# A four-layer transformer stack with cross-attention, expert and quantized sublayers

A Trainium2 kernel in raw Bass, and a series of changes to it. Each change is traced through the code, then its result is given.

The kernel keeps the activations `X`, their transposed normalised form `XT` and the transposed context `CT` in SBUF, and runs eight sublayers over them in order. Each function under `stage` takes its own semaphores, emits blocks of per-engine code, and ends with `K.nc.all_engine_barrier()`. In `cross_attention` GpSimd copies one batch of context into `ctb`, TensorE projects queries, keys and values into the PSUM banks `pj`, ScalarE copies them to `qk` and `v`, and the softmax runs per head through `sc`, `tp` and `ob`. Counting semaphores such as `ctb_ready`, `pj_done` and `pj_read` order the engines, with thresholds computed from the batch and head indices. The context has `DC = 192` rows, so its second 128-partition tile carries only `HALF_C = 64` rows.

## The inputs

The reference program's inputs, by name, type and shape:

~~~text
x: float32 [8, 256, 256]
ctx_768: float32 [8, 256, 192]
L0_xattn_Wv: float32 [128, 256]
L0_xattn_bv: float32 [128]
L0_xattn_Wt: float32 [128, 192]
L0_xattn_bt: float32 [128]
L0_ffn_shared_up: float32 [2, 128, 256]
L0_ffn_shared_down: float32 [2, 256, 128]
L0_ffn_routed_up: float32 [16, 128, 256]
L0_ffn_routed_down: float32 [16, 256, 128]
L0_ffn_router_w: float32 [16, 256]
L1_xattn_Wq: float32 [256, 1024]
L1_xattn_Wk: float32 [192, 1024]
L1_xattn_Wv: float32 [192, 1024]
L1_xattn_Wo: float32 [1024, 256]
L1_xattn_bo: float32 [256]
L1_ffn_w_gate: float32 [1024, 256]
L1_ffn_w_up: float32 [1024, 256]
L1_ffn_w_down: float32 [256, 1024]
L2_xattn_Wq: float32 [256, 512]
L2_xattn_Wk: float32 [192, 512]
L2_xattn_Wv: float32 [192, 512]
L2_xattn_Wo: float32 [512, 256]
L2_xattn_bo: float32 [256]
L2_ffn_Wv: float32 [256, 256]
L2_ffn_bv: float32 [256]
L2_ffn_Wg: float32 [8, 256]
L2_ffn_bg: float32 [8]
L2_ffn_Wp: float32 [8, 8, 256]
L2_ffn_alpha: float32 []
L2_ffn_g_r: float32 [8]
L2_ffn_b_r: float32 [8]
L2_ffn_g_c: float32 [8]
L2_ffn_b_c: float32 [8]
L2_ffn_W1: float32 [8, 32, 256]
L2_ffn_b1: float32 [8, 32]
L2_ffn_W2: float32 [8, 256, 32]
L2_ffn_b2: float32 [8, 256]
L3_xattn_W_d2v: float32 [256, 192]
L3_xattn_b_d2v: float32 [256]
L3_xattn_W_img: float32 [256, 256]
L3_xattn_b_img: float32 [256]
L3_xattn_W_txt: float32 [256, 256]
L3_xattn_b_txt: float32 [256]
L3_xattn_W_att0: float32 [128, 256]
L3_xattn_b_att0: float32 [128]
L3_xattn_W_att1: float32 [128, 256]
L3_xattn_b_att1: float32 [128]
L3_xattn_W_f1: float32 [1024, 512]
L3_xattn_b_f1: float32 [1024]
L3_xattn_W_f2: float32 [256, 1024]
L3_xattn_b_f2: float32 [256]
L3_ffn_Wr: float32 [256, 8]
L3_ffn_br: float32 [8]
L3_ffn_W1: float32 [8, 256, 1024]
L3_ffn_b1: float32 [8, 1024]
L3_ffn_W2: float32 [8, 1024, 256]
L3_ffn_b2: float32 [8, 256]
~~~

## The kernel

This version passes the check below. Parts that the changes do not touch are left out, as marked.

~~~python
import concourse.bass as bass
from concourse import mybir
from concourse.alu_op_type import AluOpType as ALU
from contextlib import ExitStack
from functools import wraps
from types import SimpleNamespace
F32 = mybir.dt.float32
BF16 = mybir.dt.bfloat16
ACT = mybir.ActivationFunctionType
AX = mybir.AxisListType.X
ds = bass.ds
P = 128
D = 256
KD = D // P
DC = 192
B, S = 8, 256
T = B * S
NT = T // P
CH = 512
NC = T // CH
TPC = CH // P
HALF_C = DC - P
LN_EPS = 1e-5
COS_EPS = 1e-8
ROUND = 12582912.0
NEG = -1.0e30
class Order:
    def __init__(self, sem):
        self.sem, self.n, self.loop = sem, 0, None
    def begin(self, index, per_trip):
        self.loop = (index, per_trip, self.n)
    def end(self, trips):
        index, per_trip, base = self.loop
        assert self.n - base == per_trip, (self.n - base, per_trip)
        self.n, self.loop = base + trips * per_trip, None
    def mark(self, ins):
        self.n += 1
        return ins.then_inc(self.sem, 1)
    def wait(self, eng):
        eng.wait_ge(self.sem, self.n if self.loop is None else self.loop[0] * self.loop[1] + self.n)
    def step(self, eng, ins):
        self.mark(ins)
        self.wait(eng)
def stage(emit):
    @wraps(emit)
    def scoped(K):
        taken = []
        def take(name):
            taken.append(K.nc.alloc_semaphore(name=name))
            return taken[-1]
        outer, K.sem = K.sem, take
        emit(K)
        K.sem = outer
        K.nc.clear_and_free_semaphores(taken)
        K.nc.all_engine_barrier()
    return scoped
def load_rows(eng, dst, src, sem):
    rows = src.shape[0]
    full = rows // P
    eng.dma_start(dst[:, 0:full, :], src[0:full * P, :].rearrange("(k p) n -> p k n", p=P)).then_inc(sem, 16)
    if rows % P:
        eng.dma_start(dst[0:rows % P, full, :], src[full * P:rows, :]).then_inc(sem, 16)
        return 32
    return 16
def start(K):
    nc, a = K.nc, K.a
    loaded, id0 = K.sem("start_loaded"), K.sem("start_ident")
    with nc.Block() as block:
        @block.sync
        def _(sp):
            sp.dma_start(K.X[:], a["x"].rearrange("b (h p) d -> p (b h) d", p=P)).then_inc(loaded, 16)
            n = 16 + load_rows(sp, K.CT, a["ctxT"], loaded)
            sp.wait_ge(loaded, n)
        @block.gpsimd
        def _(pool):
            pool.memset(K.ident[:], 0.0).then_inc(id0, 1)
            pool.memset(K.ones[:], 1.0)
            pool.memset(K.round[:], ROUND)
            pool.wait_ge(id0, 1)
            pool.affine_select(out=K.ident[:], in_=K.ident[:], compare_op=ALU.not_equal, fill=1.0, base=0,
                               pattern=[[-1, P]], channel_multiplier=1).then_inc(id0, 1)
            pool.wait_ge(id0, 2)
            pool.tensor_copy(K.identb[:], K.ident[:])
def finish(K):
    stored = K.sem("stored")
    with K.nc.Block() as block:
        @block.sync
        def _(sp):
            sp.dma_start(K.a["out"].rearrange("b (h p) d -> p (b h) d", p=P), K.X[:]).then_inc(stored, 16)
            sp.wait_ge(stored, 16)
def layernorm(K, name, load=None, quant=None):
    nc, X, XT = K.nc, K.X, K.XT
    with ExitStack() as ctx:
        def sb(n, shape, dt=F32):
            return ctx.enter_context(nc.sbuf_tensor(f"{name}_{n}", shape, dt))
        G = TPC
# ... lines 97 to 110 left out
        with nc.Block() as block:
            if load:
                @block.sync
                def _(sp):
                    load(sp)
            @block.vector
            def _(dve):
                o = K.dve_order
# ... lines 119 to 132 left out
                with dve.Fori(0, NT // G) as g:
                    if quant:
                        o.begin(g, 8)
                        dve.wait_ge(xn_ready, G * (g + 1))
                        o.step(dve, dve.tensor_reduce(amax[:], xn[:], AX, ALU.max, apply_absolute_value=True))
                        o.step(dve, dve.tensor_scalar(amax[:], amax[:], 1e-5, 1.0 / 127.0, ALU.max, ALU.mult))
                        o.mark(dve.tensor_copy(inv127[:, ds(g * G, G)], amax[:]))
# ... lines 140 to 151 left out
            def _(act):
                act.wait_ge(coef_ok, 1)
                act.activation(std, var, ACT.Sqrt).then_inc(std_ok, 1)
                act.wait_ge(coef_ok, 2)
                with act.Fori(0, NT // G) as g:
                    act.wait_ge(q_ready, g) if quant else act.wait_ge(t_done, KD * g)
                    for j in range(G):
                        act.activation(xn[:, j, :], X[:, ds(g * G + j, 1), :], ACT.Identity,
                                       bias=nmr[:, ds(g * G + j, 1)], scale=rstd[:, ds(g * G + j, 1)]).then_inc(xn_ready, 1)
                    if quant:
                        for k in range(KD):
                            act.wait_ge(t_done, KD * g + k + 1)
                            act.activation(XQT[:, k, ds(g * CH, CH)], K.bank[k][:, 0:CH // 2].bitcast(BF16), ACT.Copy).then_inc(t_read, 1)
            @block.tensor
            def _(pe):
                src, ident = (xq, K.identb) if quant else (xn, K.ident)
                with pe.Fori(0, NT // G) as g:
                    if quant:
                        pe.wait_ge(q_ready, g + 1)
                    else:
                        pe.wait_ge(xn_ready, G * (g + 1))
                    pe.wait_ge(t_read, KD * g)
                    for k in range(KD):
                        out = K.bank[k][:, 0:CH // 2].bitcast(BF16) if quant else K.bank[k][:]
                        for j in range(G):
                            last = pe.transpose(out[:, j * P:(j + 1) * P], src[:, j, k * P:(k + 1) * P], ident[:])
                        last.then_inc(t_done, 1)
@stage
def l0_cosine(K):
    nc, a, X, XT, CT, bank = K.nc, K.a, K.X, K.XT, K.CT, K.bank
    HV = 128
    with ExitStack() as ctx:
        def sb(n, shape, dt=F32):
            return ctx.enter_context(nc.sbuf_tensor("l0x_" + n, shape, dt))
# ... lines 186 to 198 left out
        with nc.Block() as block:
            @block.tensor
            def _(pe):
                with pe.Fori(0, NC) as c:
# ... lines 203 to 206 left out
                    pe.matmul(bank[1][:], wt[0:HALF_C, 1, :], CT[0:HALF_C, 1, ds(c * CH, CH)], start=False,
                              stop=True).then_inc(proj, 1)
                    pe.wait_ge(sides, 4 * c + 4)
                    for s in range(2):
# ... lines 211 to 225 left out
            def _(act):
                with act.Fori(0, NC) as c:
                    act.wait_ge(proj, c + 1)
                    act.wait_ge(dots, c)
                    act.activation(sq[:, 0, :], bank[0][:], ACT.Square, bias=bv[:]).then_inc(sides, 1)
                    act.activation(sq[:, 1, :], bank[1][:], ACT.Square, bias=bt[:]).then_inc(sides, 1)
                    act.activation(vT[:], bank[0][:], ACT.Identity, bias=bv[:]).then_inc(sides, 1)
                    act.activation(tT[:], bank[1][:], ACT.Identity, bias=bt[:]).then_inc(sides, 1)
                    act.wait_ge(norms, c + 1)
                    act.activation(norm[:], bank[2][:, 0:2 * TPC], ACT.Sqrt).then_inc(roots, 1)
# ... lines 236 to 268 left out
def router(K, name, E, k, w, bias, gates, over_all):
    nc, XT, bank = K.nc, K.XT, K.bank
    with ExitStack() as ctx:
        def sb(n, shape, dt=F32):
            return ctx.enter_context(nc.sbuf_tensor(f"{name}_{n}", shape, dt))
        W = E + 8 - k
# ... lines 275 to 277 left out
        with nc.Block() as block:
            @block.tensor
            def _(pe):
                with pe.Fori(0, NC) as c:
                    pe.wait_ge(cp, c)
                    for kk in range(KD):
                        last = pe.matmul(bank[0][0:E, :], w[:, kk, :], XT[:, kk, ds(c * CH, CH)], start=kk == 0, stop=kk == 1)
                    last.then_inc(lg, 1)
                pe.wait_ge(cp, NC)
                for t in range(NT):
                    last = pe.transpose(bank[1][:, t * E:(t + 1) * E], lT[:, t * P:(t + 1) * P], K.ident[0:E, 0:E])
                last.then_inc(tr, 1)
            @block.scalar
            def _(act):
                with act.Fori(0, NC) as c:
                    act.wait_ge(lg, c + 1)
                    if bias is None:
                        act.activation(lT[:, ds(c * CH, CH)], bank[0][0:E, :], ACT.Copy).then_inc(cp, 1)
                    else:
                        act.activation(lT[:, ds(c * CH, CH)], bank[0][0:E, :], ACT.Identity, bias=bias).then_inc(cp, 1)
                act.wait_ge(sh, 1)
                act.activation(ex[:], ex[:], ACT.Exp).then_inc(xp, 1)
# ... lines 300 to 322 left out
def experts(K, name, E, HT, up, down, b1, func, gates):
    nc, X, XT, bank = K.nc, K.X, K.XT, K.bank
    H = HT * P
    small = HT == 1
    NP = 2 if small else 1
    UB = 2 if small else 4
    YB = bank[4:8]
    with ExitStack() as ctx:
        def sb(n, shape, dt=F32):
            return ctx.enter_context(nc.sbuf_tensor(f"{name}_{n}", shape, dt))
# ... lines 333 to 344 left out
        with nc.Block() as block:
            @block.sync
            def _(sp):
                def load(e, s):
                    sp.dma_start(wu[s][:], up[ds(e, 1), :, :].rearrange("e (k p) n -> p (e k) n", p=P)).then_inc(loaded[s], 16)
                    sp.dma_start(wd[s][:], down[ds(e, 1), :, :].rearrange("e (k p) n -> p (e k) n", p=P)).then_inc(loaded[s], 16)
                for s in range(2):
                    load(s, s)
                with sp.Fori(0, E // 2 - 1) as pair:
                    for s in range(2):
                        sp.wait_ge(y_done, 2 * NC * (pair * 2 + s + 1) + 2 * (NP - 1))
                        load(pair * 2 + 2 + s, s)
# ... lines 357 to 383 left out
            def _(act):
                act.sem_inc(h_done, UB)
                with act.Fori(0, E // 2) as pair:
                    for s in range(2):
                        def chunk(c, par):
                            n = (pair * 2 + s) * NC + c
                            act.wait_ge(y_done, 2 * n)
                            for m in range(HT):
                                b = par if small else m % UB
                                act.wait_ge(up_done, n * HT + m + 1)
                                bias = {} if b1 is None else {"bias": b1(m, pair * 2 + s)}
                                act.activation(h[:, par, m, :], bank[b][:], func, **bias).then_inc(h_done, 1)
                        chunks(act, chunk)
            @block.vector
            def _(dve):
                dve.sem_inc(added, TPC * NP)
                with dve.Fori(0, E // 2) as pair:
                    for s in range(2):
                        def chunk(c, par):
                            n = (pair * 2 + s) * NC + c
                            dve.wait_ge(added, (n + NP) * TPC)
                            for half in range(2):
                                dve.wait_ge(y_done, 2 * (n + NP - 1) + half + 1)
                                for i in range(2):
                                    t = c * TPC + half * 2 + i
                                    xt = X[:, ds(t, 1), :].rearrange("p a d -> p (a d)")
                                    dve.scalar_tensor_tensor(xt, YB[par * 2 + half][:, i * D:(i + 1) * D], gates(t, pair * 2 + s), xt,
                                                             ALU.mult, ALU.add).then_inc(added, 1)
                        chunks(dve, chunk)
@stage
def l0_ffn(K):
    nc, a = K.nc, K.a
    E, NS = 16, 2
    with ExitStack() as ctx:
        w = ctx.enter_context(nc.sbuf_tensor("l0f_wr", [P, KD, E], F32))
        gates = ctx.enter_context(nc.sbuf_tensor("l0f_gates", [P, NT, NS + E], F32))
        loaded = K.sem("l0f_loaded")
        def load(sp):
            load_rows(sp, w, a["L0_ffn_router_wT"], loaded)
            sp.wait_ge(loaded, 16)
        layernorm(K, "ln0f", load)
        with nc.Block() as block:
            @block.gpsimd
            def _(pool):
                pool.memset(gates[:, :, 0:NS], 1.0)
        router(K, "l0r", E, 4, w, None, gates[:, :, NS:NS + E], True)
        experts(K, "l0e", NS + E, 1, a["L0_ffn_upT"], a["L0_ffn_downT"], None, ACT.Gelu,
                lambda t, e: gates[:, ds(t, 1), ds(e, 1)].rearrange("p a e -> p (a e)"))
def cross_attention(K, name, H, wq_d, wk_d, wv_d, wo_d, bo_d):
    nc, a, X, XT, CT, bank = K.nc, K.a, K.X, K.XT, K.CT, K.bank
    DH = 64
    HP, G, QT = H // 2, H // 8, S // P
    Q = HP + 2 * G
    R = 2 * G + 1
    sc, tp, ob, pj = bank[0:2], bank[2:4], bank[4:6], bank[6:8]
    with ExitStack() as ctx:
        def sb(n, shape, dt=F32):
            return ctx.enter_context(nc.sbuf_tensor(f"{name}_{n}", shape, dt))
        wq, wk, wv = sb("wq", [P, KD, H * DH]), sb("wk", [P, 2, H * DH]), sb("wv", [P, 2, H * DH])
        wo, bo = sb("wo", [P, HP, D]), sb("bo", [P, D])
        ctb = sb("ctb", [P, 2, S])
        qk = sb("qk", [P, HP, 2 * S])
        v = sb("v", [P, 2, H * DH])
        nmax = sb("nmax", [P, 2, QT])
        pr = sb("pr", [P, 2, QT, S])
        pt = sb("pt", [P, 2, 2 * S])
        sums, rsum = sb("sums", [P, QT, H]), sb("rsum", [P, QT, 8])
        o, oT, tmp = sb("o", [P, QT, H * DH]), sb("oT", [P, QT, HP, P]), sb("tmp", [P, QT, D])
        loaded = K.sem(name + "_loaded")
        def load(sp):
            n = load_rows(sp, wq, wq_d, loaded) + load_rows(sp, wk, wk_d, loaded) + load_rows(sp, wv, wv_d, loaded)
            n += load_rows(sp, wo, wo_d, loaded)
            sp.dma_start(bo[:], bo_d.rearrange("(a n) -> a n", a=1).partition_broadcast(P)).then_inc(loaded, 16)
            sp.wait_ge(loaded, n + 16)
        layernorm(K, name + "_ln", load)
        ctb_ready, pj_done, pj_read = (K.sem(f"{name}_{x}") for x in ("ctb", "pjdone", "pjread"))
        s_done, max_done, exp_done, t_done, pt_ready, pv_done = (
            K.sem(f"{name}_{x}") for x in ("sdone", "maxdone", "expdone", "tdone", "ptready", "pvdone"))
        o_ready = [K.sem(f"{name}_oready{q}") for q in range(QT)]
        o_read = [K.sem(f"{name}_oread{q}") for q in range(QT)]
        rs_done = K.sem(name + "_rsdone")
        EC, RC = 2, G - 1
        def schedule(eng, qkp, vp, main, drain, tail, order=None, per_trip=0):
            qkp(0)
            vp(0)
            with eng.Fori(0, B - 1) as b:
                if order:
                    order.begin(b, per_trip)
                main(b), qkp(b + 1), drain(b), vp(b + 1), tail(b)
                if order:
                    order.end(B - 1)
            main(B - 1), drain(B - 1), tail(B - 1)
        def nothing(b):
            pass
        with nc.Block() as block:
            @block.gpsimd
            def _(pool):
                def copy_context(b):
                    pool.wait_ge(pj_done, Q * b)
                    pool.tensor_copy(ctb[:, 0, :], CT[:, 0, ds(b * S, S)]).then_inc(ctb_ready, 1)
                    pool.tensor_copy(ctb[0:HALF_C, 1, :], CT[0:HALF_C, 1, ds(b * S, S)]).then_inc(ctb_ready, 1)
                with pool.Fori(0, B) as b:
                    copy_context(b)
            @block.tensor
            def _(pe):
                def qk_products(b):
                    pe.wait_ge(ctb_ready, 2 * (b + 1))
                    for p in range(HP):
                        pe.wait_ge(pj_read, b * Q + p)
                        t, w = pj[p % 2], slice(p * P, (p + 1) * P)
                        for k in range(KD):
                            pe.matmul(t[:, 0:S], wq[:, k, w], XT[:, k, ds(b * S, S)], start=k == 0, stop=k == KD - 1)
                        pe.matmul(t[:, S:2 * S], wk[:, 0, w], ctb[:, 0, :], start=True, stop=False)
                        pe.matmul(t[:, S:2 * S], wk[0:HALF_C, 1, w], ctb[0:HALF_C, 1, :], start=False, stop=True).then_inc(pj_done, 1)
                def v_products(b):
                    for u in range(2 * G):
                        kt, g = u % 2, u // 2
                        n = HP + u
                        pe.wait_ge(pj_read, b * Q + n)
                        t, w = pj[n % 2], slice(g * CH, (g + 1) * CH)
                        pe.matmul(t[:], ctb[:, 0, kt * P:(kt + 1) * P], wv[:, 0, w], start=True, stop=False)
                        pe.matmul(t[:], ctb[0:HALF_C, 1, kt * P:(kt + 1) * P], wv[0:HALF_C, 1, w], start=False,
                                  stop=True).then_inc(pj_done, 1)
                def scores(b, h):
                    n = b * H + h
                    pe.wait_ge(pj_read, b * Q + h // 2 + 2)
                    pe.wait_ge(exp_done, 2 * n)
                    r = slice((h % 2) * DH, (h % 2 + 1) * DH)
                    for q in range(QT):
                        last = pe.matmul(sc[h % 2][:, q * S:(q + 1) * S], qk[r, h // 2, q * P:(q + 1) * P],
                                         qk[r, h // 2, S:2 * S], start=True, stop=True)
                    last.then_inc(s_done, 1)
                def turn(b, h):
                    n = b * H + h
                    pe.wait_ge(exp_done, 2 * (n + 1) + EC)
                    pe.wait_ge(pt_ready, n)
                    for kt in range(2):
                        for q in range(QT):
                            c = (kt * QT + q) * P
                            last = pe.transpose(tp[h % 2][:, c:c + P], pr[:, h % 2, q, kt * P:(kt + 1) * P], K.ident[:])
                    last.then_inc(t_done, 1)
                def values(b, h):
                    n = b * H + h
                    g = h // 8
                    pe.wait_ge(pt_ready, n + 2)
                    if h == 0:
                        pe.wait_ge(pj_read, (b + 1) * Q + 1)
                    for q in range(QT):
                        if h % 8 == 0:
                            pe.wait_ge(o_read[q], b * R + g)
                        for kt in range(2):
                            c = (kt * QT + q) * P
                            last = pe.matmul(ob[q][:, (h % 8) * DH:(h % 8 + 1) * DH], pt[:, h % 2, c:c + P],
                                             v[:, kt, h * DH:(h + 1) * DH], start=kt == 0, stop=kt == 1)
                    last.then_inc(pv_done, 1)
                def main(b):
# ... lines 540 to 549 left out
                def tail(b):
                    for g in range(G):
                        for q in range(QT):
                            pe.wait_ge(o_read[q], b * R + G + g)
                            for i in range(4):
                                last = pe.transpose(ob[q][:, i * P:(i + 1) * P], o[:, q, (g * 4 + i) * P:(g * 4 + i + 1) * P], K.ident[:])
                            last.then_inc(o_ready[q], 1)
                    for q in range(QT):
                        pe.wait_ge(o_read[q], b * R + 2 * G)
                        for p in range(HP):
                            last = pe.matmul(ob[q][:, 0:D], oT[:, q, p, :], wo[:, p, :], start=p == 0, stop=p == HP - 1)
                        last.then_inc(o_ready[q], 1)
                schedule(pe, qk_products, v_products, main, drain, tail)
            @block.scalar
            def _(act):
                act.sem_inc(pj_read, 1)
                act.sem_inc(exp_done, EC)
                def copy_qk(b):
                    act.wait_ge(s_done, H * b)
                    for p in range(HP):
                        act.wait_ge(pj_done, b * Q + p + 1)
                        act.activation(qk[:, p, 0:S], pj[p % 2][:, 0:S], ACT.Copy, scale=DH ** -0.5)
                        act.activation(qk[:, p, S:2 * S], pj[p % 2][:, S:2 * S], ACT.Copy).then_inc(pj_read, 1)
                def copy_v(b):
                    act.wait_ge(pv_done, H * b + 1)
                    for u in range(2 * G):
                        n = HP + u
                        act.wait_ge(pj_done, b * Q + n + 1)
                        act.activation(v[:, u % 2, (u // 2) * CH:(u // 2 + 1) * CH], pj[n % 2][:], ACT.Copy).then_inc(pj_read, 1)
                def main(b):
                    for h in range(H):
                        n = b * H + h
                        act.wait_ge(max_done, n + 1)
                        act.wait_ge(t_done, n)
                        if h % 8 == 0:
                            act.wait_ge(rs_done, b * G + h // 8)
                        for q in range(QT):
                            act.activation(pr[:, h % 2, q, :], sc[h % 2][:, q * S:(q + 1) * S], ACT.Exp, bias=nmax[:, h % 2, q:q + 1],
                                           accum_out=sums[:, q, h:h + 1]).then_inc(exp_done, 1)
                schedule(act, copy_qk, copy_v, main, nothing, nothing)
            @block.vector
            def _(dve):
                order = K.dve_order
                dve.sem_inc(pt_ready, 1)
                dve.sem_inc(t_done, 1)
                dve.sem_inc(pv_done, 1)
                if RC:
                    dve.sem_inc(rs_done, RC)
                def maximum(b, h):
                    n = b * H + h
                    dve.wait_ge(s_done, n + 1)
                    dve.wait_ge(exp_done, 2 * n)
                    dve.tensor_reduce(nmax[:, h % 2, :], sc[h % 2][:].rearrange("p (q s) -> p q s", q=QT), AX, ALU.max,
                                      negate=True).then_inc(max_done, 1)
                def copy_turned(b, h):
                    n = b * H + h
# ... lines 606 to 608 left out
                def normalise(b, g):
                    dve.wait_ge(pv_done, b * H + 8 * (g + 1) + 1)
                    dve.wait_ge(o_read[QT - 1], b * R + g)
                    dve.reciprocal(rsum[:], sums[:, :, g * 8:(g + 1) * 8]).then_inc(rs_done, 1)
                    dve.wait_ge(rs_done, b * G + g + 1 + RC)
                    for q in range(QT):
                        dve.tensor_tensor(o[:, q, g * CH:(g + 1) * CH].rearrange("p (h d) -> p h d", d=DH),
                                          ob[q][:].rearrange("p (h d) -> p h d", d=DH),
                                          rsum[:, q, :].unsqueeze(2).to_broadcast([P, 8, DH]), ALU.mult).then_inc(o_read[q], 1)
                def main(b):
                    for h in range(H):
# ... lines 620 to 624 left out
                def drain(b):
                    copy_turned(b, H - 1)
                    normalise(b, G - 1)
# ... lines 628 to 640 left out
def l1_xattn(K):
    a = K.a
    cross_attention(K, "l1x", 16, a["L1_xattn_Wq"], a["L1_xattn_Wk"], a["L1_xattn_Wv"], a["L1_xattn_Wo"], a["L1_xattn_bo"])
def l2_xattn(K):
    a = K.a
    cross_attention(K, "l2x", 8, a["L2_xattn_Wq"], a["L2_xattn_Wk"], a["L2_xattn_Wv"], a["L2_xattn_Wo"], a["L2_xattn_bo"])
def ternary(K, name, weights, ones_bank=None):
    nc = K.nc
    with ExitStack() as ctx:
        n_w = len(weights)
        asum = ctx.enter_context(nc.sbuf_tensor(name + "_asum", [P, n_w], F32))
        thr = ctx.enter_context(nc.sbuf_tensor(name + "_thr", [P, 2, n_w], F32))
        below = [ctx.enter_context(nc.sbuf_tensor(f"{name}_below{i}", list(w.shape), BF16)) for i, (w, _, _, _) in enumerate(weights)]
        summed, total, ready = K.sem(name + "_summed"), K.sem(name + "_total"), K.sem(name + "_thr")
        loaded = [K.sem(f"{name}_loaded{i}") for i in range(n_w)]
        with nc.Block() as block:
            @block.sync
            def _(sp):
                for i, (w, src, _, _) in enumerate(weights):
                    load_rows(sp, w, src, loaded[i])
            @block.vector
            def _(dve):
                o = K.dve_order
                o.step(dve, dve.memset(asum[:], 0.0))
                for i, (w, src, _, _) in enumerate(weights):
                    rows = src.shape[0]
                    dve.wait_ge(loaded[i], 16 * (1 + (rows % P > 0)))
                    if rows % P == 0:
                        o.mark(dve.tensor_reduce(asum[:, i:i + 1], w[:].rearrange("p k n -> p (k n)"), AX, ALU.add, apply_absolute_value=True))
                    else:
                        o.step(dve, dve.tensor_reduce(asum[:, i:i + 1], w[:, 0, :], AX, ALU.add, apply_absolute_value=True))
                        o.step(dve, dve.tensor_reduce(thr[0:rows - P, 0, i:i + 1], w[0:rows - P, 1, :], AX, ALU.add, apply_absolute_value=True))
                        o.mark(dve.tensor_tensor(asum[0:rows - P, i:i + 1], asum[0:rows - P, i:i + 1], thr[0:rows - P, 0, i:i + 1], ALU.add))
                o.wait(dve)
# ... lines 675 to 694 left out
            def _(pe):
                pe.wait_ge(summed, 1)
                pe.matmul(K.bank[0][:, 0:n_w], K.ones[:], asum[:], start=True, stop=True).then_inc(total, 1)
def row_parts(rows):
    full = rows // P
# ... lines 700 to 702 left out
def l1_ffn(K):
    nc, a, X, bank = K.nc, K.a, K.X, K.bank
    N = 1024
    KN = N // P
    with ExitStack() as ctx:
        def sb(n, shape, dt=F32):
            return ctx.enter_context(nc.sbuf_tensor("l1f_" + n, shape, dt))
# ... lines 710 to 712 left out
        with ExitStack() as wctx:
            wg, wu, wd = (wctx.enter_context(nc.sbuf_tensor("l1f_" + n, s, F32)) for n, s in
# ... lines 715 to 725 left out
        with nc.Block() as block:
# ... lines 727 to 755 left out
            def _(act):
                act.wait_ge(scl_ok, 2)
                with act.Fori(0, NT) as t:
                    act.wait_ge(gate_done, t + 1)
                    act.wait_ge(h_ok, t)
                    act.activation(g[:, 0:CH], gb[0][:], ACT.Silu, scale=sg[:, ds(t, 1)])
                    act.activation(g[:, CH:N], gb[1][:], ACT.Silu, scale=sg[:, ds(t, 1)]).then_inc(gate_ok, 1)
                    act.wait_ge(turned, t + 1)
                    act.wait_ge(y_done, t)
                    act.activation(hT[:].rearrange("p i n -> p (i n)"), tb[:].bitcast(BF16), ACT.Copy).then_inc(hT_ok, 1)
            @block.vector
            def _(dve):
                o = K.dve_order
                dve.tensor_scalar(sg[:], inv[:], scale[:, 0:1], None, ALU.mult).then_inc(scl_ok, 1)
                dve.tensor_scalar(su[:], inv[:], scale[:, 1:2], None, ALU.mult).then_inc(scl_ok, 1)
                dve.wait_ge(scl_ok, 2)
                with dve.Fori(0, NT) as t:
# ... lines 773 to 792 left out
def l2_ffn(K):
    nc, a, X, XT, bank = K.nc, K.a, K.X, K.XT, K.bank
    E, INNER, PROJ, TOP = 8, 32, 8, 2
    NH = E * INNER
    N1 = E + NH + E * PROJ
    W = E + 8 - TOP
    with ExitStack() as ctx:
        def sb(n, shape, dt=F32):
            return ctx.enter_context(nc.sbuf_tensor("l2f_" + n, shape, dt))
# ... lines 802 to 824 left out
        with nc.Block() as block:
# ... lines 826 to 857 left out
            def _(act):
                act.wait_ge(al, 1)
                act.activation(alpha[:], alpha[:], ACT.Sigmoid).then_inc(sg, 1)
                with act.Fori(0, NC) as c:
                    act.wait_ge(y_done, TPC * c)
                    for m in range(KD):
                        act.wait_ge(v_done, KD * c + m + 1)
                        act.activation(vT[:, m, :], bank[m][:], ACT.Identity, bias=bv[:, m:m + 1]).then_inc(v_ok, 1)
                    act.wait_ge(css_ok, c + 1)
                    act.activation(z[:, 1, :, :].rearrange("p t e -> p (t e)"), css[:], ACT.Sqrt, scale=1.0 / PROJ).then_inc(c_ok, 1)
                    act.wait_ge(var_ok, c + 1)
                    act.activation(var[:], var[:], ACT.Sqrt).then_inc(std_ok, 1)
                    act.wait_ge(sh, c + 1)
                    act.activation(ex[:], ex[:], ACT.Exp).then_inc(xp, 1)
                    act.activation(hid[:], r[:, :, E:E + NH], ACT.Silu).then_inc(silu, 1)
                    act.wait_ge(turned, c + 1)
                    act.activation(weT[:], bank[0][0:E, :], ACT.Copy).then_inc(t_ok, 1)
                    act.activation(hT[:, 0, :], bank[6][:], ACT.Copy).then_inc(t_ok, 1)
            @block.vector
            def _(dve):
# ... lines 878 to 925 left out
def global_quant(K, name, items):
# ... lines 927 to 929 left out
    with ExitStack() as ctx:
        def sb(n, shape, dt=F32):
            return ctx.enter_context(nc.sbuf_tensor(f"{name}_{n}", shape, dt))
# ... lines 933 to 935 left out
        with nc.Block() as block:
# ... lines 937 to 965 left out
            def _(pe):
                pe.wait_ge(maxed, n_i)
                pe.transpose(K.bank[0][0:n_i, 0:P], item_max[:], K.ident[:]).then_inc(turned, 1)
                pe.wait_ge(topped, 1)
                pe.matmul(K.bank[1][:, 0:n_i], top[:].to_broadcast([n_i, P]), K.ident[0:n_i, 0:n_i], start=True, stop=True).then_inc(spread, 1)
            @block.scalar
            def _(act):
                act.wait_ge(inv_ok, n_i)
                for i, (parts, _) in enumerate(items):
                    for x, q in parts:
                        p = x.shape[0]
                        act.activation(x, x, ACT.Identity, bias=K.round[0:p, :], scale=inv[0:p, i:i + 1]).then_inc(scaled, 1)
def bit_linear(K, name, jobs, relu=False):
    nc = K.nc
    units = [(j, m) for j, job in enumerate(jobs) for m in range(job[3].shape[1])]
    R = min(4, len(units))
    assert len(units) % R == 0
    with ExitStack() as ctx:
        scale = ctx.enter_context(nc.sbuf_tensor(name + "_scale", [P, len(jobs)], F32))
        scale_ok, done, read = K.sem(name + "_scale"), K.sem(name + "_done"), K.sem(name + "_read")
        with nc.Block() as block:
            @block.vector
            def _(dve):
                for j, job in enumerate(jobs):
                    dve.tensor_tensor(scale[:, j:j + 1], job[4], job[5], ALU.mult).then_inc(scale_ok, 1)
            @block.tensor
            def _(pe):
                with pe.Fori(0, NC) as c:
                    for u, (j, m) in enumerate(units):
                        q, qw, rows = jobs[j][:3]
                        pe.wait_ge(read, c * len(units) + u + 1)
                        kts = -(-rows // P)
                        for k in range(kts):
                            p = min(P, rows - k * P)
                            last = pe.matmul(K.bank[u % R][:], qw[0:p, k, m * P:(m + 1) * P], q[0:p, k, ds(c * CH, CH)], start=k == 0, stop=k == kts - 1)
                        last.then_inc(done, 1)
            @block.scalar
            def _(act):
                act.sem_inc(read, R)
                act.wait_ge(scale_ok, len(jobs))
                with act.Fori(0, NC) as c:
                    for u, (j, m) in enumerate(units):
                        out, bias = jobs[j][3], jobs[j][6]
                        act.wait_ge(done, c * len(units) + u + 1)
                        act.activation(out[:, m, ds(c * CH, CH)], K.bank[u % R][:], ACT.Relu if relu else ACT.Identity,
                                       bias=bias[:, m:m + 1], scale=scale[:, j:j + 1]).then_inc(read, 1)
def shared_key_attention(K, name, F, kv):
    nc, bank = K.nc, K.bank
    NB, QT, A = 2, S // P, len(kv)
    with ExitStack() as ctx:
        def sb(n, shape, dt=F32):
            return ctx.enter_context(nc.sbuf_tensor(f"{name}_{n}", shape, dt))
# ... lines 1018 to 1022 left out
        with nc.Block() as block:
            @block.gpsimd
            def _(pool):
                with pool.Fori(0, B // NB) as g:
                    for i in range(A):
                        n = g * A + i
                        pool.wait_ge(t_done, n)
                        pool.tensor_copy(kb[:].rearrange("p b s -> p (b s)"), kv[i][:, ds(g * NB * S, NB * S)]).then_inc(kb_ok, 1)
            @block.tensor
            def _(pe):
# ... lines 1033 to 1062 left out
            def _(act):
                with act.Fori(0, B // NB) as g:
                    for i in range(A):
                        n = g * A + i
                        act.wait_ge(t_done, n)
                        for b in range(NB):
                            act.wait_ge(max_ok, NB * n + b + 1)
                            for q in range(QT):
                                x = b * QT + q
                                act.activation(pr[:, b, q, :], bank[b][:, q * S:(q + 1) * S], ACT.Exp, bias=nmax[:, x:x + 1],
                                               scale=D ** -0.5, accum_out=sums[:, x:x + 1]).then_inc(exp_ok, 1)
                        act.wait_ge(s_done, (NB + NB) * n + NB + 1)
                        act.wait_ge(y_done, n)
                        act.activation(kt[:].rearrange("p b k s -> p (b k s)"), bank[2][:], ACT.Copy).then_inc(kt_ok, 1)
            @block.vector
            def _(dve):
# ... lines 1079 to 1111 left out
def l3_xattn(K):
    nc, a, X, XT, CT, bank = K.nc, K.a, K.X, K.XT, K.CT, K.bank
    N = 1024
    KN = N // P
    with ExitStack() as ctx:
        def sb(n, shape, dt=F32, c=ctx):
            return c.enter_context(nc.sbuf_tensor("l3x_" + n, shape, dt))
# ... lines 1119 to 1136 left out
        with ExitStack() as c1:
# ... lines 1138 to 1143 left out
            VIS, FUSED = CT, XT
# ... lines 1145 to 1147 left out
            IMG = VIS
# ... lines 1149 to 1151 left out
                def _(dve):
                    for k in range(KD):
                        K.dve_order.step(dve, dve.tensor_reduce(avg[:, k, :], IMG[:, k, :].rearrange("p (b s) -> p b s", s=S), AX, ALU.add))
                    dve.tensor_scalar(avg[:], avg[:], 1.0 / S, None, ALU.mult)
# ... lines 1156 to 1162 left out
            with nc.Block() as block:
                @block.vector
                def _(dve):
                    for k in range(KD):
                        dve.tensor_copy(qa[:, 2 + k, :].rearrange("p (b s) -> p b s", s=S), avg_q[:, k, :].unsqueeze(2).to_broadcast([P, B, S]))
            bit_linear(K, "l3l3", [(qa, q["f1"], 2 * D, hid, s[:, 4:5], wsc["f1"], bias["f1"])], relu=True)
        qh, out_scale = sb("qh", [P, KN, T], BF16, hctx), sb("oscale", [P, 1], F32, hctx)
        tmp = sb("tmp", [P, 2, D], F32, hctx)
        global_quant(K, "l3q4", [([(hid[:, k, :], qh[:, k, :]) for k in range(KN)], s[:, 5:6])])
        y_done, y_read = K.sem("l3x_ydone"), K.sem("l3x_yread")
        with nc.Block() as block:
            @block.tensor
            def _(pe):
                with pe.Fori(0, NT // 2) as g:
                    for i in range(2):
                        pe.wait_ge(y_read, 2 * g + i + 1)
                        for k in range(KN):
                            last = pe.matmul(bank[i][:, 0:D], qh[:, k, ds((g * 2 + i) * P, P)], q["f2"][:, k, :], start=k == 0, stop=k == KN - 1)
                        last.then_inc(y_done, 1)
            @block.vector
            def _(dve):
                o = K.dve_order
                dve.sem_inc(y_read, 2)
                o.step(dve, dve.tensor_tensor(out_scale[:], s[:, 5:6], wsc["f2"], ALU.mult))
                with dve.Fori(0, NT // 2) as g:
                    o.begin(g, 2)
                    for i in range(2):
                        dve.wait_ge(y_done, 2 * g + i + 1)
                        dve.scalar_tensor_tensor(tmp[:, i, :], bank[i][:, 0:D], out_scale[:], bias["f2"][:], ALU.mult, ALU.add).then_inc(y_read, 1)
                        dve.wait_ge(y_read, 2 * g + i + 3)
                        xt = X[:, ds(g * 2 + i, 1), :]
                        o.mark(dve.tensor_tensor(xt, xt, tmp[:, i:i + 1, :], ALU.add))
                    o.wait(dve)
                    o.end(NT // 2)
        hctx.close()
@stage
def l3_ffn(K):
    nc, a, X, bank = K.nc, K.a, K.X, K.bank
    E, N = 8, 1024
    with ExitStack() as ctx:
        def sb(n, shape, dt=F32):
            return ctx.enter_context(nc.sbuf_tensor("l3f_" + n, shape, dt))
# ... lines 1205 to 1213 left out
        layernorm(K, "l3f_ln", load)
        router(K, "l3r", E, 2, w, br[:], gates[:], False)
        turned, copied, biased = (K.sem("l3f_" + n) for n in ("turned", "copied", "biased"))
        with nc.Block() as block:
            @block.tensor
            def _(pe):
                for c in range(NC):
                    for j in range(TPC):
                        last = pe.transpose(bank[c][0:E, j * P:(j + 1) * P], gates[:, c * TPC + j, :], K.ident[:])
                    last.then_inc(turned, 1)
                for c in range(NC):
                    pe.wait_ge(copied, c + 1)
                    if c >= 2:
                        pe.wait_ge(copied, NC)
                    for j in range(TPC):
                        t = c * TPC + j
                        bk = bank[4 + (t // 2) % 4] if c < 2 else bank[(t // 2) % 4]
                        last = pe.matmul(bk[:, (t % 2) * D:(t % 2 + 1) * D], gT[:, t * P:(t + 1) * P], b2[:], start=True, stop=True)
                        last.then_inc(biased, 1)
            @block.scalar
            def _(act):
                for c in range(NC):
                    act.wait_ge(turned, c + 1)
                    act.activation(gT[:, c * CH:(c + 1) * CH], bank[c][0:E, :], ACT.Copy).then_inc(copied, 1)
            @block.vector
            def _(dve):
                for t in range(NT):
                    dve.wait_ge(biased, t - t % 2 + 2)
                    bk = bank[4 + (t // 2) % 4] if t < 2 * TPC else bank[(t // 2) % 4]
                    dve.tensor_tensor(X[:, t, :], X[:, t, :], bk[:, (t % 2) * D:(t % 2 + 1) * D], ALU.add)
        experts(K, "l3e", E, N // P, a["L3_ffn_W1"], a["L3_ffn_W2"],
                lambda m, e: b1[:, ds(e, 1), m], ACT.Relu, lambda t, e: gates[:, ds(t, 1), ds(e, 1)].rearrange("p a e -> p (a e)"))
def build(nc, a, first=0, last=7):
    with ExitStack() as ctx:
        K = SimpleNamespace(nc=nc, a=a)
        K.sem = lambda n: ctx.enter_context(nc.semaphore(n))
        def sb(n, shape, dt=F32):
            return ctx.enter_context(nc.sbuf_tensor(n, shape, dt))
        K.X, K.XT, K.CT = sb("X", [P, NT, D]), sb("XT", [P, KD, T]), sb("CT", [P, 2, T])
        K.ident, K.identb, K.ones = sb("ident", [P, P]), sb("identb", [P, P], BF16), sb("ones", [P, P])
        K.round, K.carry = sb("round", [P, 1]), sb("carry", [P, 1])
        K.bank = [ctx.enter_context(nc.psum_tensor(f"bank{i}", [P, CH], F32)) for i in range(8)]
        K.dve_order, K.act_order, K.pool_order = (Order(K.sem(n)) for n in ("dve_order", "act_order", "pool_order"))
        stages = [l0_cosine, l0_ffn, l1_xattn, l1_ffn, l2_xattn, l2_ffn, l3_xattn, l3_ffn]
        start(K)
        for sublayer in stages[first:last + 1]:
            sublayer(K)
        finish(K)
def _t(w):
    import numpy as np
    return np.ascontiguousarray(np.swapaxes(w, -1, -2))
def arrays(inputs):
    import numpy as np
    i = {k: np.asarray(v) for k, v in inputs.items()}
    r = {"x": i["x"], "ctxT": _t(i["ctx_768"].reshape(T, DC))}
# ... lines 1269 to 1278 left out
    def feature_columns(b):
        return np.moveaxis(b.reshape(b.shape[:-1] + (-1, P)), -1, 0)
# ... lines 1281 to 1296 left out
def kernel(**inputs):
    import concourse.bacc as bacc
    from concourse.bass_utils import run_bass_kernel_spmd
    nc = bacc.Bacc("TRN2", target_bir_lowering=False, num_devices=1)
    data = arrays(inputs)
    aps = {n: nc.dram_tensor("in_" + n, v.shape, mybir.dt.from_np(v.dtype), kind="ExternalInput").ap() for n, v in data.items()}
    aps["out"] = nc.dram_tensor("out_x", (B, S, D), F32, kind="ExternalOutput").ap()
# ... lines 1304 to 1307 left out
~~~

## The check

Each version is built for the chip and then run in the instruction-level simulator with its race detector on. The run must end, and the outputs must be finite and agree with the reference within bounds. A version can fail by a data race (a PSUM bank conflict among them), a semaphore race, a deadlock, NaN or inf, wrong values, a read of memory that it has not written, or a refusal by the build. The simulator fills memory that was never written with NaN and refuses most reads of bytes that still belong to an earlier tile.

## Change 1, to the kernel above

~~~diff
--- before.py
+++ after.py
@@ -494,7 +494,7 @@
                         for k in range(KD):
                             pe.matmul(t[:, 0:S], wq[:, k, w], XT[:, k, ds(b * S, S)], start=k == 0, stop=k == KD - 1)
                         pe.matmul(t[:, S:2 * S], wk[:, 0, w], ctb[:, 0, :], start=True, stop=False)
-                        pe.matmul(t[:, S:2 * S], wk[0:HALF_C, 1, w], ctb[0:HALF_C, 1, :], start=False, stop=True).then_inc(pj_done, 1)
+                        pe.matmul(t[:, S:2 * S], wk[:, 1, w], ctb[:, 1, :], start=False, stop=True).then_inc(pj_done, 1)
                 def v_products(b):
                     for u in range(2 * G):
                         kt, g = u % 2, u // 2
@@ -502,7 +502,7 @@
                         pe.wait_ge(pj_read, b * Q + n)
                         t, w = pj[n % 2], slice(g * CH, (g + 1) * CH)
                         pe.matmul(t[:], ctb[:, 0, kt * P:(kt + 1) * P], wv[:, 0, w], start=True, stop=False)
-                        pe.matmul(t[:], ctb[0:HALF_C, 1, kt * P:(kt + 1) * P], wv[0:HALF_C, 1, w], start=False,
+                        pe.matmul(t[:], ctb[:, 1, kt * P:(kt + 1) * P], wv[:, 1, w], start=False,
                                   stop=True).then_inc(pj_done, 1)
                 def scores(b, h):
                     n = b * H + h
~~~

The change makes the second-tile context matmuls in `qk_products` and `v_products` contract over all 128 partitions instead of the first `HALF_C`. Two things are to be checked: whether partitions 64 to 127 of `ctb[:, 1, :]` hold written, finite values when these matmuls read them, and whether the same partitions of `wk[:, 1, :]` and `wv[:, 1, :]` are written so that the extra products add zero.

`copy_context` writes `ctb[:, 0, :]` and `ctb[0:HALF_C, 1, :]`, so tile 1 of `ctb` is written on 64 partitions. The new operand `ctb[:, 1, :]` spans 128. Partitions 64 to 127 have no writer, so the first place does not hold.

`wk` and `wv` are filled by `load_rows`. For the 192 context rows `full` is 1, and the remainder goes to `dst[0:rows % P, full, :]`, again 64 partitions. Both tensors are allocated inside `cross_attention`, after the contexts of `l0_ffn` have closed, so the upper half of tile 1 holds nothing of theirs, only what earlier holders of those bytes left. The extra 64 products are therefore not known to be zero.

The first instruction to reach this is in `qk_products(0)`, `p` = 0: `pe.matmul(t[:, S:2 * S], wk[:, 1, w], ctb[:, 1, :], start=False, stop=True)`. By the Trainium skill's TensorE page the stationary operand, here `wk`, sits in the array before the moving one streams. The read of `wk` breaks first; `ctb` is second, and `wv` comes only in `v_products`.

Verdict: it reads memory that it has not written, or goes out of bounds.

Result: the version read memory that it had not written, or went out of bounds.

~~~text
RuntimeError: Attempt to read data for sbuf tensor l1x_wk (id: 47) accessed memory that's potentially conflicting with
  - l0r_rep (line 273, 
~~~

## Change 2, to the kernel above

~~~diff
--- before.py
+++ after.py
@@ -2,8 +2,6 @@
 from concourse import mybir
 from concourse.alu_op_type import AluOpType as ALU
 from contextlib import ExitStack
-from functools import wraps
-from types import SimpleNamespace
 F32 = mybir.dt.float32
 BF16 = mybir.dt.bfloat16
 ACT = mybir.ActivationFunctionType
@@ -24,6 +22,8 @@
 COS_EPS = 1e-8
 ROUND = 12582912.0
 NEG = -1.0e30
+class Shared:
+    pass
 class Order:
     def __init__(self, sem):
         self.sem, self.n, self.loop = sem, 0, None
@@ -42,7 +42,6 @@
         self.mark(ins)
         self.wait(eng)
 def stage(emit):
-    @wraps(emit)
     def scoped(K):
         taken = []
         def take(name):
@@ -71,6 +70,9 @@
             sp.dma_start(K.X[:], a["x"].rearrange("b (h p) d -> p (b h) d", p=P)).then_inc(loaded, 16)
             n = 16 + load_rows(sp, K.CT, a["ctxT"], loaded)
             sp.wait_ge(loaded, n)
+        @block.vector
+        def _(dve):
+            dve.memset(K.CT[HALF_C:P, 1, :], 0.0)
         @block.gpsimd
         def _(pool):
             pool.memset(K.ident[:], 0.0).then_inc(id0, 1)
@@ -442,7 +444,7 @@
         wq, wk, wv = sb("wq", [P, KD, H * DH]), sb("wk", [P, 2, H * DH]), sb("wv", [P, 2, H * DH])
         wo, bo = sb("wo", [P, HP, D]), sb("bo", [P, D])
         ctb = sb("ctb", [P, 2, S])
-        qk = sb("qk", [P, HP, 2 * S])
+        qk = sb("qk", [P, HP, 3 * S])
         v = sb("v", [P, 2, H * DH])
         nmax = sb("nmax", [P, 2, QT])
         pr = sb("pr", [P, 2, QT, S])
@@ -461,7 +463,7 @@
             K.sem(f"{name}_{x}") for x in ("sdone", "maxdone", "expdone", "tdone", "ptready", "pvdone"))
         o_ready = [K.sem(f"{name}_oready{q}") for q in range(QT)]
         o_read = [K.sem(f"{name}_oread{q}") for q in range(QT)]
-        rs_done = K.sem(name + "_rsdone")
+        rs_done, zeroed = K.sem(name + "_rsdone"), K.sem(name + "_zeroed")
         EC, RC = 2, G - 1
         def schedule(eng, qkp, vp, main, drain, tail, order=None, per_trip=0):
             qkp(0)
@@ -480,14 +482,13 @@
             def _(pool):
                 def copy_context(b):
                     pool.wait_ge(pj_done, Q * b)
-                    pool.tensor_copy(ctb[:, 0, :], CT[:, 0, ds(b * S, S)]).then_inc(ctb_ready, 1)
-                    pool.tensor_copy(ctb[0:HALF_C, 1, :], CT[0:HALF_C, 1, ds(b * S, S)]).then_inc(ctb_ready, 1)
+                    pool.tensor_copy(ctb[:], CT[:, :, ds(b * S, S)]).then_inc(ctb_ready, 1)
                 with pool.Fori(0, B) as b:
                     copy_context(b)
             @block.tensor
             def _(pe):
                 def qk_products(b):
-                    pe.wait_ge(ctb_ready, 2 * (b + 1))
+                    pe.wait_ge(ctb_ready, b + 1)
                     for p in range(HP):
                         pe.wait_ge(pj_read, b * Q + p)
                         t, w = pj[p % 2], slice(p * P, (p + 1) * P)
@@ -508,10 +509,9 @@
                     n = b * H + h
                     pe.wait_ge(pj_read, b * Q + h // 2 + 2)
                     pe.wait_ge(exp_done, 2 * n)
-                    r = slice((h % 2) * DH, (h % 2 + 1) * DH)
                     for q in range(QT):
-                        last = pe.matmul(sc[h % 2][:, q * S:(q + 1) * S], qk[r, h // 2, q * P:(q + 1) * P],
-                                         qk[r, h // 2, S:2 * S], start=True, stop=True)
+                        last = pe.matmul(sc[h % 2][:, q * S:(q + 1) * S], qk[:, h // 2, (h % 2) * S + q * P:(h % 2) * S + (q + 1) * P],
+                                         qk[:, h // 2, 2 * S:3 * S], start=True, stop=True)
                     last.then_inc(s_done, 1)
                 def turn(b, h):
                     n = b * H + h
@@ -559,6 +559,7 @@
                         for p in range(HP):
                             last = pe.matmul(ob[q][:, 0:D], oT[:, q, p, :], wo[:, p, :], start=p == 0, stop=p == HP - 1)
                         last.then_inc(o_ready[q], 1)
+                pe.wait_ge(zeroed, 4)
                 schedule(pe, qk_products, v_products, main, drain, tail)
             @block.scalar
             def _(act):
@@ -568,8 +569,10 @@
                     act.wait_ge(s_done, H * b)
                     for p in range(HP):
                         act.wait_ge(pj_done, b * Q + p + 1)
-                        act.activation(qk[:, p, 0:S], pj[p % 2][:, 0:S], ACT.Copy, scale=DH ** -0.5)
-                        act.activation(qk[:, p, S:2 * S], pj[p % 2][:, S:2 * S], ACT.Copy).then_inc(pj_read, 1)
+                        for i in range(2):
+                            r = slice(i * DH, (i + 1) * DH)
+                            act.activation(qk[r, p, i * S:(i + 1) * S], pj[p % 2][r, 0:S], ACT.Copy, scale=DH ** -0.5)
+                        act.activation(qk[:, p, 2 * S:3 * S], pj[p % 2][:, S:2 * S], ACT.Copy).then_inc(pj_read, 1)
                 def copy_v(b):
                     act.wait_ge(pv_done, H * b + 1)
                     for u in range(2 * G):
@@ -590,6 +593,11 @@
             @block.vector
             def _(dve):
                 order = K.dve_order
+                dve.memset(wk[HALF_C:P, 1, :], 0.0).then_inc(zeroed, 1)
+                dve.memset(wv[HALF_C:P, 1, :], 0.0).then_inc(zeroed, 1)
+                for i in range(2):
+                    other = slice((1 - i) * DH, (2 - i) * DH)
+                    dve.memset(qk[other, :, i * S:(i + 1) * S], 0.0).then_inc(zeroed, 1)
                 dve.sem_inc(pt_ready, 1)
                 dve.sem_inc(t_done, 1)
                 dve.sem_inc(pv_done, 1)
@@ -1245,7 +1253,8 @@
                 lambda m, e: b1[:, ds(e, 1), m], ACT.Relu, lambda t, e: gates[:, ds(t, 1), ds(e, 1)].rearrange("p a e -> p (a e)"))
 def build(nc, a, first=0, last=7):
     with ExitStack() as ctx:
-        K = SimpleNamespace(nc=nc, a=a)
+        K = Shared()
+        K.nc, K.a = nc, a
         K.sem = lambda n: ctx.enter_context(nc.semaphore(n))
         def sb(n, shape, dt=F32):
             return ctx.enter_context(nc.sbuf_tensor(n, shape, dt))
~~~

The change zeroes spare rows of `K.CT`, `wk` and `wv`, gives each head of a pair its own zero-padded query block in `qk`, merges the context copies, replaces `SimpleNamespace` and drops `wraps`. Two things are to be checked: whether the other head's rows in `qk` are zero whenever `scores` reads them, and whether the single `ctb_ready` increment per batch follows a copy of written `CT` rows only.

For `i` = 0 the vector engine zeroes `qk` partitions 64 to 127, columns 0 to 255; for `i` = 1, partitions 0 to 63, columns 256 to 511. `copy_qk` writes the complementary halves and puts the keys in columns 512 to 767, so no batch overwrites a zero. Two `qk` memsets plus those of `wk` and `wv` give four increments, and `pe.wait_ge(zeroed, 4)` precedes `schedule`. The other head's finite key rows thus meet zeros. The pair's last copy carries `pj_read`, on a queue that is strict FIFO by the Trainium skill's PSUM page.

`load_rows` writes tile 0 of `CT` and 64 partitions of tile 1; `start` now memsets `K.CT[HALF_C:P, 1, :]`, the remaining 64. `l0_cosine` ends in `K.nc.all_engine_barrier()` before `l1_xattn`. The merged copy reads written rows only and increments `ctb_ready` once per trip, which matches `b + 1`. Its wait for `Q * b` covers all earlier reads of `ctb`.

`Shared` takes the same attributes, and `build` calls each `scoped` directly through `sublayer(K)`.

Verdict: it passes the check.

Result: the version passed the check.

## Change 3, to the kernel above

~~~diff
--- before.py
+++ after.py
@@ -480,14 +480,13 @@
             def _(pool):
                 def copy_context(b):
                     pool.wait_ge(pj_done, Q * b)
-                    pool.tensor_copy(ctb[:, 0, :], CT[:, 0, ds(b * S, S)]).then_inc(ctb_ready, 1)
-                    pool.tensor_copy(ctb[0:HALF_C, 1, :], CT[0:HALF_C, 1, ds(b * S, S)]).then_inc(ctb_ready, 1)
+                    pool.tensor_copy(ctb[:], CT[:, :, ds(b * S, S)]).then_inc(ctb_ready, 1)
                 with pool.Fori(0, B) as b:
                     copy_context(b)
             @block.tensor
             def _(pe):
                 def qk_products(b):
-                    pe.wait_ge(ctb_ready, 2 * (b + 1))
+                    pe.wait_ge(ctb_ready, b + 1)
                     for p in range(HP):
                         pe.wait_ge(pj_read, b * Q + p)
                         t, w = pj[p % 2], slice(p * P, (p + 1) * P)
~~~

The change replaces the two context copies in `copy_context` with one copy over all partitions and both tiles, and halves the `ctb_ready` count that `qk_products` awaits. Two things are to be checked: whether every row of `CT[:, :, ds(b * S, S)]` that the copy reads has been written, and whether one `ctb_ready` increment per batch matches the wait for `b + 1`.

`load_rows(sp, K.CT, a["ctxT"], loaded)` sees 192 rows. `full` is 1, so one transfer fills tile 0 on 128 partitions, and the second fills `dst[0:rows % P, full, :]`, which is partitions 0 to 63 of tile 1. `build` allocates `K.CT` as `[P, 2, T]` before any stage runs, and `start` gives partitions 64 to 127 of tile 1 no value. The new source `CT[:, :, ds(b * S, S)]` spans 128 partitions, 2 tiles and 256 columns. At `b` = 0 the wait for `Q * b` is a wait for 0, so in `l1_xattn` the first copy reads 64 partitions by 256 columns that were never written.

The counts agree: each of the 8 trips gives one increment, and `qk_products` waits for `b + 1`, so no engine would hang on `ctb_ready`.

The matmuls still take `wk[0:HALF_C, 1, w]` and `ctb[0:HALF_C, 1, :]`. On a chip the extra rows would be moved and never used; what is broken is the simulator's rule against reading unwritten memory.

Verdict: it reads memory that it has not written, or goes out of bounds.

Result: the version read memory that it had not written, or went out of bounds.

~~~text
RuntimeError: Attempt to read data for sbuf tensor CT (id: 8) accessed memory that's partially uninitialized
~~~

## Change 4, on top of change 2

~~~diff
--- before.py
+++ after.py
@@ -495,7 +495,7 @@
                         for k in range(KD):
                             pe.matmul(t[:, 0:S], wq[:, k, w], XT[:, k, ds(b * S, S)], start=k == 0, stop=k == KD - 1)
                         pe.matmul(t[:, S:2 * S], wk[:, 0, w], ctb[:, 0, :], start=True, stop=False)
-                        pe.matmul(t[:, S:2 * S], wk[0:HALF_C, 1, w], ctb[0:HALF_C, 1, :], start=False, stop=True).then_inc(pj_done, 1)
+                        pe.matmul(t[:, S:2 * S], wk[:, 1, w], ctb[:, 1, :], start=False, stop=True).then_inc(pj_done, 1)
                 def v_products(b):
                     for u in range(2 * G):
                         kt, g = u % 2, u // 2
@@ -503,7 +503,7 @@
                         pe.wait_ge(pj_read, b * Q + n)
                         t, w = pj[n % 2], slice(g * CH, (g + 1) * CH)
                         pe.matmul(t[:], ctb[:, 0, kt * P:(kt + 1) * P], wv[:, 0, w], start=True, stop=False)
-                        pe.matmul(t[:], ctb[0:HALF_C, 1, kt * P:(kt + 1) * P], wv[0:HALF_C, 1, w], start=False,
+                        pe.matmul(t[:], ctb[:, 1, kt * P:(kt + 1) * P], wv[:, 1, w], start=False,
                                   stop=True).then_inc(pj_done, 1)
                 def scores(b, h):
                     n = b * H + h
~~~

The change makes the second-tile context matmuls in `qk_products` and `v_products` contract over all 128 partitions instead of the first `HALF_C`. Two things are to be checked: whether partitions 64 to 127 of `wk[:, 1, :]` and `wv[:, 1, :]` are zero before the tensor engine first reads them, and whether those partitions of `ctb[:, 1, :]` hold written, finite values for every batch.

`wk` and `wv` are allocated afresh in each call of `cross_attention`. `load_rows` writes tile 0 and `dst[0:rows % P, full, :]`, 64 partitions of tile 1. The vector engine's `dve.memset(wk[HALF_C:P, 1, :], 0.0)` and its twin for `wv` cover partitions 64 to 127, disjoint from the transfers. They are two of the four increments behind `pe.wait_ge(zeroed, 4)`, which stands before `schedule` and so before the first matmul of `qk_products(0)` and `v_products(0)`. The weights there are zero when first read.

`copy_context` copies all of `CT[:, :, ds(b * S, S)]` into `ctb[:]`. Rows 64 to 127 of tile 1 come from the memset in `start` over all `T` columns, so each of the 8 batches gets zeros there. `qk_products` waits for `ctb_ready` at `b + 1`, and `v_products(b)` follows it on the same engine. The next copy waits for `pj_done` at `Q * (b + 1)`, which counts all `HP + 2 * G` products of batch `b`. Each of the 64 extra terms is 0 times 0, so the sums keep their 192-row values.

Verdict: it passes the check.

Result: the version passed the check.

## Change 5, on top of change 4

~~~diff
--- before.py
+++ after.py
@@ -482,13 +482,14 @@
             def _(pool):
                 def copy_context(b):
                     pool.wait_ge(pj_done, Q * b)
-                    pool.tensor_copy(ctb[:], CT[:, :, ds(b * S, S)]).then_inc(ctb_ready, 1)
+                    pool.tensor_copy(ctb[:, 0, :], CT[:, 0, ds(b * S, S)]).then_inc(ctb_ready, 1)
+                    pool.tensor_copy(ctb[0:HALF_C, 1, :], CT[0:HALF_C, 1, ds(b * S, S)]).then_inc(ctb_ready, 1)
                 with pool.Fori(0, B) as b:
                     copy_context(b)
             @block.tensor
             def _(pe):
                 def qk_products(b):
-                    pe.wait_ge(ctb_ready, b + 1)
+                    pe.wait_ge(ctb_ready, 2 * (b + 1))
                     for p in range(HP):
                         pe.wait_ge(pj_read, b * Q + p)
                         t, w = pj[p % 2], slice(p * P, (p + 1) * P)
~~~

The change splits the context copy in `copy_context` into a full first tile and the first `HALF_C` rows of the second, with `qk_products` awaiting two `ctb_ready` increments per batch. Two things are to be checked: whether all rows of `ctb[:, 1, :]` that the 128-partition matmuls read have been written, and whether the `ctb_ready` wait of `2 * (b + 1)` matches the increments.

The version it starts from has `wk[:, 1, w]` against `ctb[:, 1, :]` in `qk_products` and `ctb[:, 1, kt * P:(kt + 1) * P]` in `v_products`, all over 128 partitions. The two copies now write `ctb[:, 0, :]` and `ctb[0:HALF_C, 1, :]`, so tile 1 gets 64 partitions. `ctb` is a separate tensor from `CT`: the zeros that `start` puts in `K.CT[HALF_C:P, 1, :]` no longer reach it. Partitions 64 to 127 of tile 1, 256 columns each, are left without a writer.

The counts agree: two increments per trip, awaited as `2 * (b + 1)`, so `qk_products(0)` passes at 2. It has also passed `pe.wait_ge(zeroed, 4)`, so the upper rows of `wk` are written and zero. The second context matmul at `p` = 0 then reads `ctb[:, 1, :]` and meets the unwritten half; `v_products` would read the same bytes later.

The zero weights do not excuse this read.

Verdict: it reads memory that it has not written, or goes out of bounds.

Result: the version read memory that it had not written, or went out of bounds.

~~~text
RuntimeError: Attempt to read data for sbuf tensor l1x_ctb (id: 51) accessed memory that's partially uninitialized
~~~
